# A change to a kernel

A Trainium2 kernel in raw Bass. Each change is traced through the code before it is run; then its result is given, and at the end why.

## The inputs

From the reference program:

~~~python
kernel_name = 'mk_xattn_ffn_d1_seqx_r8_7d802f'
~~~

The reference program's inputs, by name, type and shape:

~~~text
x: float32 [8, 56, 128]
ctx_768: float32 [8, 1500, 96]
L0_xattn_Wq: float32 [128, 512]
L0_xattn_Wk: float32 [96, 512]
L0_xattn_Wv: float32 [96, 512]
L0_xattn_Wout: float32 [512, 128]
L0_xattn_bout: float32 [128]
L0_ffn_clip_x: float32 [1]
L0_ffn_clip_down: float32 [1]
L0_ffn_w_gate: float32 [352, 128]
L0_ffn_w_up: float32 [352, 128]
L0_ffn_w_down: float32 [128, 352]
~~~

## The kernel

This version passes the check below. Parts that the changes do not touch are left out, as marked.

~~~python
import concourse.bass as bass
from concourse import mybir
from contextlib import ExitStack
F32 = mybir.dt.float32
F32R = mybir.dt.float32r
BF16 = mybir.dt.bfloat16
ACT = mybir.ActivationFunctionType
ALU = mybir.AluOpType
AX = mybir.AxisListType
B, S, D = 8, 56, 128
M, C = 1500, 96
H, DH = 8, 64
F = 352
KT = 125
T = M // KT
HQ = H * S
G = 4
GQ = HQ // G
MC = 500
NM = M // MC
CHUNKS = G * NM
PAIRS = B // 2
TOK = 2 * S
ALLTOK = B * S
LAG = 3
CTX_STEPS = (4, 6, 7, 9)
CHUNK_PLAN = (0, 2, 1, 2, 1, 2, 1, 2, 1)
FIRST_CHUNK_PLAN = (0, 0, 2, 2, 1, 2, 2, 1, 2)
DVE_HEADS = 2
RING = 4
SCALE = DH ** -0.5
EPS = 1e-5
QMAX = 127.0
ROUND = 1.5 * 2.0 ** 23
FT = [(0, 128), (128, 128), (256, 96)]
def program(nc, x_d, ctxT_d, ctx_d, wqT_d, wkT_d, wvT_d, wout_d, bout_d, clipx_d, clipd_d,
            wg_d, wu_d, wd_d, out_d):
    stack = ExitStack()
    with stack:
        def sb(name, shape, dt=F32):
            return stack.enter_context(nc.sbuf_tensor(name, shape, dt))
        def ps(name, cols=512, dt=F32):
            return stack.enter_context(nc.psum_tensor(name, [128, cols], dt))
        def sem(name):
            return stack.enter_context(nc.semaphore(name))
        ident = sb("ident", [128, 128])
# ... lines 47 to 66 left out
        xh = sb("xh", [TOK, PAIRS, D])
# ... lines 68 to 92 left out
        wt2 = sb("wt2", [128, 6 * D + F], BF16)
        wgT, wuT = sb("wgT", [D, F], BF16), sb("wuT", [D, F], BF16)
        wdT = sb("wdT", [128, 3, D], BF16)
        wmax = sb("wmax", [128, 7])
        wscale, winv = sb("wscale", [128, 7]), sb("winv", [128, 7])
        xmax = sb("xmax", [TOK, PAIRS])
        xmax1 = sb("xmax1", [TOK, 1])
        xs = sb("xs", [128, 3])
        xscale = sb("xscale", [128, 6])
        xhT = sb("xhT", [D, ALLTOK])
        xt1, xt2 = sb("xt1", [D, ALLTOK]), sb("xt2", [D, ALLTOK], BF16)
        xq = sb("xq", [D, ALLTOK], BF16)
        silu = sb("silu", [128, 3, ALLTOK])
        hh = sb("hh", [128, 3, ALLTOK])
        hmax = sb("hmax", [128, 3])
        hmax1 = sb("hmax1", [128, 1])
        hs = sb("hs", [128, 3])
        ht1, ht2 = sb("ht1", [128, 3, ALLTOK]), sb("ht2", [128, 3, ALLTOK], BF16)
        hq = sb("hq", [128, 3, ALLTOK], BF16)
        x1T, y = sb("x1T", [D, ALLTOK]), sb("y", [D, ALLTOK])
        warm = sb("warm", [1, 2])
        filler = sb("filler", [128, 1], BF16)
        q_full = [buf[0:C, j, S:ALLTOK] for buf in (silu, hh, ht1) for j in range(3)]
        p_s = [ps(f"p_s{i}") for i in range(2)]
        p_m = ps("p_m", NM * 512)
        p_o = [ps(f"p_o{i}") for i in range(2)]
        p_x = ps("p_x")
        p_mb = [p_m[:, 512 * i:512 * i + 512] for i in range(NM)]
        q_banks = [p_s[0], p_s[1], p_o[0], p_o[1]]
        g_banks = [p_s[0], p_s[1], p_x]
        u_banks = p_mb
        names = """x_loaded qk_loaded vo_loaded bias_loaded ffn_loaded ident_made consts_made
            ln_step pow_made xn_made xnT_made xnT_copied wqk_made wqk_copied wvo_made wvo_copied
            q_made q_hi_made q_lo_made ones_made q_copied
            ctxT_hi_made ctxT_lo_made ctx_hi_made ctx_lo_made
            max_scored chunk_max_made max_made scored exp_made lo_made pv_done norm_step attn_made
            projected x1_made ln2_step veps2_made pow2_made xh_made
            w_step w_step2 warm_made first_q_made first_q_lo_made last_q_lo_made filler_made row_made w_quantised wT_made wT_copied clip_exp clip_step
            xhT_made xhT_copied xmax_step xmax3_step xscale_made xmax_spread x_quantised gate_made up_made silu_made h_step
            hmax_ready hmax_spread h_step2 q_full_made last_attn_made x1T_made x1T_copied h_quantised y_made y_step out_stored act_warm""".split()
        sems = {n: sem(n) for n in names}
        s = type("Sems", (), sems)
        ctxT_loaded = [sem(f"ctxT_loaded{p}") for p in range(2)]
        ctx_loaded = [sem(f"ctx_loaded{p}") for p in range(2)]
        max_moved = [sem(f"max_moved{p}") for p in range(2)]
        block = stack.enter_context(nc.Block())
        def batches(eng, batch):
            batch(0, 0, 0, True, False)
            with eng.Fori(1, PAIRS) as i:
                batch(2 * i - 1, 1, i - 1, False, False)
                batch(2 * i, 0, i, False, False)
            batch(B - 1, 1, PAIRS - 1, False, True)
        @block.sync
        def _(sp):
            def load_ctx(b, par, half):
                sp.dma_start(ctxT_in[par][:, :], ctxT_d[bass.ds(b, 1), :, :].rearrange("o c m -> (o c) m"))\
                    .then_inc(ctxT_loaded[par], 16)
                sp.dma_start(ctx_in[par][:, :, :].rearrange("k t c -> k (t c)"),
                             ctx_d[bass.ds(b, 1), :, :].rearrange("o k n -> (o k) n"))\
                    .then_inc(ctx_loaded[par], 16)
            def move_max(b, par):
                for g in range(G):
                    sp.wait_ge(s.max_made, G * b + g + 1)
                    sp.dma_start(q_now[par][C:C + 1, g * GQ:(g + 1) * GQ].bitcast(F32),
                                 maxima[par][:, g:g + 1]).then_inc(max_moved[par], 16)
            sp.dma_start(x_in[:, :, :], x_d).then_inc(s.x_loaded, 16)
            sp.dma_start(wqT[:, :, :], wqT_d).then_inc(s.qk_loaded, 16)
            load_ctx(0, 0, 0)
            sp.wait_ge(s.qk_loaded, 32)
            load_ctx(1, 1, 0)
            sp.dma_start(wg[:, 0:2, :], wg_d[0:256, :].rearrange("(t p) h -> p t h", p=128)).then_inc(s.ffn_loaded, 16)
            sp.dma_start(wg[0:96, 2, :], wg_d[256:F, :]).then_inc(s.ffn_loaded, 16)
            sp.dma_start(wu[:, 0:2, :], wu_d[0:256, :].rearrange("(t p) h -> p t h", p=128)).then_inc(s.ffn_loaded, 16)
            sp.dma_start(wu[0:96, 2, :], wu_d[256:F, :]).then_inc(s.ffn_loaded, 16)
            sp.dma_start(wd[:, :], wd_d).then_inc(s.ffn_loaded, 16)
            def load_second_next(b, par, half):
                sp.wait_ge(s.ctxT_lo_made, b + 1)
                sp.wait_ge(s.ctx_lo_made, b + 1)
                load_ctx(b + 2, par, half)
            load_second_next(0, 0, 0)
            move_max(1, 1)
            with sp.Fori(1, PAIRS - 1) as i:
                load_second_next(2 * i - 1, 1, i)
                move_max(2 * i, 0)
                load_second_next(2 * i, 0, i)
                move_max(2 * i + 1, 1)
            load_second_next(B - 3, 1, 0)
            move_max(B - 2, 0)
            move_max(B - 1, 1)
            sp.wait_ge(s.y_step, 2)
            sp.dma_start(out_d, y[:, :]).then_inc(s.out_stored, 16)
            sp.wait_ge(s.out_stored, 16)
        @block.gpsimd
        def _(pool):
            pool.memset(ident[:, :], 0.0).then_inc(s.ident_made, 1)
            pool.wait_ge(s.ident_made, 1)
            pool.memset(minus_half[:, :], -0.5).then_inc(s.consts_made, 1)
            pool.wait_ge(s.consts_made, 1)
            pool.affine_select(out=ident[:, :], in_=ident[:, :], compare_op=ALU.not_equal, fill=1.0,
                               base=0, pattern=[[-1, 128]], channel_multiplier=1).then_inc(s.ident_made, 1)
            pool.wait_ge(s.ident_made, 2)
            pool.tensor_copy(ident16[:, :], ident[:, :]).then_inc(s.ident_made, 1)
            pool.wait_ge(s.ident_made, 3)
            def ones(p):
                pool.memset(ctxT_hi[p][C:C + 1, :].bitcast(F32), -1.0).then_inc(s.ones_made, 1)
                pool.wait_ge(s.ones_made, 2 * p + 1)
                pool.memset(ctx_hi[p][:, :, C:D].bitcast(F32), 1.0).then_inc(s.ones_made, 1)
                pool.wait_ge(s.ones_made, 2 * p + 2)
            ones(0)
            pool.wait_ge(s.ln_step, 3)
            pool.tensor_tensor(rstd[:, :], veps[:, :], minus_half[:, :], ALU.pow).then_inc(s.pow_made, 1)
            pool.wait_ge(s.pow_made, 1)
            ones(1)
            pool.wait_ge(s.ctxT_hi_made, 1)
            pool.tensor_tensor(ctxT_lo[0][:, :], ctxT_in[0][:, :], ctxT_hi[0][0:C, :], ALU.subtract)\
                .then_inc(s.ctxT_lo_made, 1)
            for h in range(H - DVE_HEADS):
                pool.wait_ge(s.q_full_made, h + 1)
                pool.tensor_tensor(q_lo[:, 1:B, h * S:(h + 1) * S],
                                   q_full[h].rearrange("p (b i) -> p b i", i=S),
                                   q_hi[:, 1:B, h * S:(h + 1) * S], ALU.subtract).then_inc(s.q_lo_made, 1)
            def batch(b, par, half, first, last):
                for t in range(T):
                    n = T * b + t
                    k = t % RING
                    pool.wait_ge(s.exp_made, 2 * n + 2)
                    pool.tensor_tensor(e_lo[:, k, :], e_full[:, k, :], e_hi[:, k, :], ALU.subtract)\
                        .then_inc(s.lo_made, 1)
                    if not first and not last and par == 0 and t == 8:
                        pool.wait_ge(s.veps2_made, half)
                        pool.tensor_tensor(rstd2[:, :], veps2[:, :], minus_half[:, 0:1], ALU.pow)\
                            .then_inc(s.pow2_made, 1)
            batches(pool, batch)
            pool.wait_ge(s.veps2_made, PAIRS)
            pool.tensor_tensor(rstd2[:, :], veps2[:, :], minus_half[:, 0:1], ALU.pow).then_inc(s.pow2_made, 1)
        @block.scalar
        def _(act):
# ... lines 230 to 242 left out
            act.wait_ge(s.xnT_made, 1)
            act.activation(xnT[:, 0:TOK], p_mb[2][:, 0:TOK], ACT.Copy).then_inc(s.xnT_copied, 1)
            for g in range(G):
                act.wait_ge(s.first_q_made, g + 1)
                act.activation(q_now[0][0:C, g * GQ:(g + 1) * GQ], q_banks[g][0:C, 0:GQ], ACT.Copy)\
                    .then_inc(s.q_copied, 1)
            act.wait_ge(s.xnT_made, 2)
            act.activation(xnT[:, TOK:ALLTOK], p_x[:, TOK:ALLTOK], ACT.Copy).then_inc(s.xnT_copied, 1)
            act.wait_ge(s.bias_loaded, 48)
            act.activation(sig127[:, :], clips[:, :], ACT.Exp, scale=-1.0).then_inc(s.clip_exp, 1)
            def row_copy(k, cols):
                act.wait_ge(s.row_made, k + 1)
                act.activation(q_now[0][C:C + 1, cols], p_x[C:C + 1, cols], ACT.Copy)\
                    .then_inc(max_moved[0], 8 * G)
            for h in range(H):
# ... lines 258 to 264 left out
                if h < H - DVE_HEADS:
                    act.activation(q_full[h], q_psum, ACT.Copy).then_inc(s.q_full_made, 1)
            act.wait_ge(s.q_hi_made, H)
            def copy_q(b, par):
                act.activation(q_now[par][0:C, :], q_hi[:, bass.ds(b, 1), :].rearrange("c o n -> c (o n)"),
                               ACT.Copy).then_inc(s.q_copied, 1)
            def split_ctx_hi(b, par, half, part):
                if part == 0:
                    act.wait_ge(ctx_loaded[par], 16 * half + 16)
                tiles = slice(part * 3, part * 3 + 3)
                act.activation(ctx_hi[par][:, tiles, 0:C], ctx_in[par][:, tiles, :], ACT.Copy)\
                    .then_inc(s.ctx_hi_made, 1)
            def batch(b, par, half, first, last):
                if not last and not first:
                    copy_q(b + 1, 1 - par)
                for t in range(T):
                    n = T * b + t
                    k = t % RING
                    if first and t == 1:
                        copy_q(b + 1, 1 - par)
                    if first and t in (2, 6):
                        part = t // 4
                        act.wait_ge(s.wvo_made, part + 1)
                        act.activation(wvo[:, 4 * part:4 * part + 4, :],
                                       p_x[0:C, 0:4 * D].rearrange("p (h c) -> p h c", c=D), ACT.Copy)\
                            .then_inc(s.wvo_copied, 1)
                    if not last and t in CTX_STEPS:
                        split_ctx_hi(b + 1, 1 - par, half + par, CTX_STEPS.index(t))
                    act.wait_ge(s.scored, n + 1)
                    if not (first and t < RING):
                        act.wait_ge(s.pv_done, n - RING + 1)
                    act.activation(e_hi[:, k, :], p_s[t % 2][0:KT, 0:HQ], ACT.Exp, scale=SCALE)\
                        .then_inc(s.exp_made, 1)
                    act.activation(e_full[:, k, :], p_s[t % 2][0:KT, 0:HQ], ACT.Exp, scale=SCALE)\
                        .then_inc(s.exp_made, 1)
            batches(act, batch)
            act.activation(warm[:, :], sig127[0:1, :], ACT.Silu).then_inc(s.act_warm, 1)
            act.wait_ge(s.xhT_made, 1)
            act.activation(xhT[:, :], p_s[1][:, 0:ALLTOK], ACT.Copy).then_inc(s.xhT_copied, 1)
            act.wait_ge(s.x1T_made, 1)
            act.activation(x1T[:, :], p_s[0][:, 0:ALLTOK], ACT.Copy).then_inc(s.x1T_copied, 1)
            act.wait_ge(s.xscale_made, 1)
            for f, (f0, fn) in enumerate(FT):
                act.wait_ge(s.gate_made, f + 1)
                act.activation(silu[0:fn, f, :], g_banks[f][0:fn, 0:ALLTOK], ACT.Silu,
                               scale=xscale[0:fn, f:f + 1]).then_inc(s.silu_made, 1)
        @block.vector
        def _(dve):
            dve.memset(filler[:, :], 0.0).then_inc(s.filler_made, 1)
            dve.memset(warm[:, :], 0.0).then_inc(s.warm_made, 1)
            dve.memset(hmax[:, :], 0.0)
            dve.memset(wmax[:, :], 1.0).then_inc(s.w_step, 1)
            dve.wait_ge(s.x_loaded, 16)
            for p in range(PAIRS):
                last = dve.bn_stats(stats[:, p, :], x_in[:, p, :])
            last.then_inc(s.ln_step, 1)
            dve.wait_ge(s.ln_step, 1)
            for p in range(PAIRS):
                last = dve.bn_aggr(mv[:, p, :], stats[:, p, :])
            last.then_inc(s.ln_step, 1)
            dve.wait_ge(s.ln_step, 2)
            dve.tensor_scalar(veps[:, :], mv[:, :, 1], EPS, None, ALU.add).then_inc(s.ln_step, 1)
            dve.wait_ge(s.ln_step, 3)
            dve.wait_ge(s.pow_made, 1)
            newton(dve, rstd[:, :], nt[:, :], veps[:, :], s.ln_step, 3)
            def split_ctxT_hi(b, par, half, first=False):
                dve.wait_ge(ctxT_loaded[par], 16 * half + 16)
                if not first:
                    dve.wait_ge(s.scored, T * (b - 1))
                dve.tensor_copy(ctxT_hi[par][0:C, :], ctxT_in[par][:, :]).then_inc(s.ctxT_hi_made, 1)
            for p in range(PAIRS):
                if p == 1:
                    split_ctxT_hi(0, 0, 0, True)
                dve.tensor_scalar(xn[:, p, :], x_in[:, p, :], mv[:, p, 0:1], rstd[:, p:p + 1],
                                  ALU.subtract, ALU.mult).then_inc(s.xn_made, 1)
            def split_ctxT_lo(b, par):
                dve.wait_ge(s.ctxT_hi_made, b + 1)
                dve.tensor_tensor(ctxT_lo[par][:, :], ctxT_in[par][:, :], ctxT_hi[par][0:C, :], ALU.subtract)\
                    .then_inc(s.ctxT_lo_made, 1)
            def split_ctx_lo(b, par):
                dve.wait_ge(s.ctx_hi_made, 4 * (b + 1))
                dve.tensor_tensor(ctx_lo[par][:, :, :], ctx_in[par][:, :, :], ctx_hi[par][:, :, 0:C],
                                  ALU.subtract).then_inc(s.ctx_lo_made, 1)
            def chunk(b, c):
                dve.wait_ge(s.max_scored, CHUNKS * b + c + 1)
                dve.reduce_max(chunk_max[:, c // NM, c % NM:c % NM + 1], p_mb[c % NM][0:GQ, 0:MC], AX.X)\
                    .then_inc(s.chunk_max_made, 1)
            def group(b, par, g):
                dve.wait_ge(s.chunk_max_made, CHUNKS * b + NM * g + NM)
                dve.reduce_max(maxima[par][:, g:g + 1], chunk_max[:, g, :], AX.X).then_inc(s.max_made, 1)
            def first_q_lo(g):
                dve.wait_ge(s.q_copied, g + 1)
                cols = slice(g * GQ, (g + 1) * GQ)
                dve.tensor_tensor(q_lo[:, 0, cols], q_banks[g][0:C, 0:GQ], q_now[0][0:C, cols], ALU.subtract)\
                    .then_inc(s.first_q_lo_made, 1)
# ... lines 360 to 371 left out
            for h in range(H - DVE_HEADS, H):
                dve.wait_ge(s.q_hi_made, h + 1)
                heads_q = slice(h * S, (h + 1) * S)
                dve.tensor_tensor(q_lo[:, 1:B, heads_q],
                                  q_banks[h % 4][0:C, S:ALLTOK].rearrange("p (b i) -> p b i", i=S),
                                  q_hi[:, 1:B, heads_q], ALU.subtract).then_inc(s.last_q_lo_made, 1)
            def normalise(b, par, step):
                done = 5 * b
                if step == 0:
                    dve.wait_ge(s.pv_done, T * b + T)
                    dve.transpose(den_t[:, :], p_o[par][C:128, 0:HQ]).then_inc(s.norm_step, 1)
                elif step == 1:
                    dve.wait_ge(s.norm_step, done + 1)
                    dve.reciprocal(inv_t[0:32, :], den_t[:, :].rearrange("p (k j) -> p k j", j=32)[:, :, 0])\
                        .then_inc(s.norm_step, 1)
                elif step == 2:
                    dve.wait_ge(s.norm_step, done + 2)
                    dve.tensor_copy(inv_t[32:64, :], inv_t[0:32, :]).then_inc(s.norm_step, 1)
                    dve.tensor_copy(inv_t[64:96, :], inv_t[0:32, :]).then_inc(s.norm_step, 1)
                elif step == 3:
                    dve.wait_ge(s.norm_step, done + 4)
                    dve.transpose(inv[:, :], inv_t[:, :].unsqueeze(2).to_broadcast([C, HQ // 32, 32]))\
                        .then_inc(s.norm_step, 1)
                else:
                    dve.wait_ge(s.norm_step, done + 5)
                    dve.tensor_tensor(attn[:, :, par, :], p_o[par][0:C, 0:HQ].rearrange("p (h i) -> p h i", i=S),
                                      inv[:, :].rearrange("p (h i) -> p h i", i=S), ALU.mult)\
                        .then_inc(s.attn_made, 1)
# ... lines 400 to 413 left out
            def residual(p, step):
# ... lines 415 to 427 left out
                else:
                    dve.wait_ge(s.ln2_step, 6 * p + 2)
                    dve.tensor_scalar(veps2[:, :], mv2[:, 1:2], EPS, None, ALU.add).then_inc(s.veps2_made, 1)
            def layernorm2(p):
                dve.wait_ge(s.pow2_made, p + 1)
                newton(dve, rstd2[:, :], nt2[:, :], veps2[:, :], s.ln2_step, 6 * p + 2)
                dve.tensor_scalar(xh[:, bass.ds(p, 1), :].rearrange("t o n -> t (o n)"), x1_now[:, :],
                                  mv2[:, 0:1], rstd2[:, :], ALU.subtract, ALU.mult).then_inc(s.xh_made, 1)
            def quantise_weights():
                dve.wait_ge(s.ffn_loaded, 80)
                for k, w in ((0, wg), (3, wu)):
                    dve.reduce_max(wmax[:, k:k + 2], w[:, 0:2, :], AX.X, apply_absolute_value=True)
                    dve.reduce_max(wmax[0:96, k + 2:k + 3], w[0:96, 2, :], AX.X, apply_absolute_value=True)
                dve.reduce_max(wmax[:, 6:7], wd[:, :], AX.X, apply_absolute_value=True).then_inc(s.w_step, 1)
                dve.wait_ge(s.w_step, 2)
                dve.tensor_scalar(wscale[:, :], wmax[:, :], 1.0 / QMAX, None, ALU.mult).then_inc(s.w_step, 1)
                dve.wait_ge(s.w_step, 3)
                dve.reciprocal(winv[:, :], wscale[:, :]).then_inc(s.w_step, 1)
                dve.wait_ge(s.w_step, 4)
                jobs = [(w[0:fn, f, :], q[0:fn, f, :], winv[0:fn, k + f:k + f + 1], slice((k + f) * D, (k + f + 1) * D))
                        for k, w, q in ((0, wg, wg_q), (3, wu, wu_q)) for f, (_, fn) in enumerate(FT)]
                jobs += [(wd[:, :], wd_q[:, :], winv[:, 6:7], slice(6 * D, 6 * D + F))]
                for w, q, r, cols in jobs:
                    dve.tensor_scalar(wt1[0:w.shape[0], cols], w, r, ROUND, ALU.mult, ALU.add).then_inc(s.w_step, 1)
                for n, (w, q, r, cols) in enumerate(jobs):
                    fn = w.shape[0]
                    dve.wait_ge(s.w_step, 5 + n)
                    dve.tensor_scalar(wt2[0:fn, cols], wt1[0:fn, cols], ROUND, QMAX, ALU.subtract, ALU.min)\
                        .then_inc(s.w_step2, 1)
                for n, (w, q, r, cols) in enumerate(jobs):
                    dve.wait_ge(s.w_step2, 1 + n)
                    dve.tensor_scalar(q, wt2[0:w.shape[0], cols], -QMAX - 1, None, ALU.max)\
                        .then_inc(s.w_quantised, 1)
            def copy_weights():
                src = p_x[:, :].bitcast(BF16)
                for k, dst in enumerate((wgT[:, :], wuT[:, :], wdT[:, :, :])):
                    dve.wait_ge(s.wT_made, k + 1)
                    if k < 2:
                        dve.tensor_copy(dst, src[:, 0:F]).then_inc(s.wT_copied, 1)
                    else:
                        dve.tensor_copy(dst[:, 0:2, :], src[:, 0:2 * D].rearrange("p (f n) -> p f n", n=D))
                        dve.tensor_copy(dst[0:96, 2, :], src[0:96, 2 * D:3 * D]).then_inc(s.wT_copied, 1)
            def batch(b, par, half, first, last):
                nxt, nhalf = b + 1, half + par
                if not last and not first:
                    split_ctxT_hi(nxt, 1 - par, nhalf)
                split_ctx_lo(b, par)
                if first:
                    dve.wait_ge(s.bias_loaded, 48)
                    dve.tensor_tensor(xb[:, :, :], x_in[:, :, :],
                                      bout[:, :].unsqueeze(1).to_broadcast([TOK, PAIRS, D]), ALU.add)
                    dve.wait_ge(s.clip_exp, 1)
                    dve.tensor_scalar(sig127[:, :], sig127[:, :], 1.0, QMAX, ALU.add, ALU.mult)\
                        .then_inc(s.clip_step, 1)
                    dve.wait_ge(s.clip_step, 1)
                    dve.reciprocal(sig127[:, :], sig127[:, :]).then_inc(s.attn_made, 1)
                if last:
                    for step in range(5):
                        normalise(b - 1, 1 - par, step)
                    quantise_weights()
                    copy_weights()
                    return
                for c in range(CHUNKS):
                    chunk(nxt, c)
                    if not first and 2 <= c <= 6:
                        normalise(b - 1, 1 - par, c - 2)
                    if not first and par == 0 and 8 <= c:
                        residual(half - 1, c - 8)
                    if c >= NM and c % NM == 0:
                        group(nxt, 1 - par, c // NM - 1)
                group(nxt, 1 - par, G - 1)
                split_ctxT_lo(nxt, 1 - par)
                if not first and par == 0:
                    layernorm2(half - 1)
            batches(dve, batch)
            dve.reduce_max(xmax[:, 0:3], xh[:, 0:3, :], AX.X, apply_absolute_value=True).then_inc(s.xmax3_step, 1)
            dve.wait_ge(s.xmax3_step, 1)
            dve.reduce_max(xmax[:, 2:3], xmax[:, 0:3], AX.X).then_inc(s.xmax_step, 1)
            normalise_last()
            for step in range(4):
                residual(PAIRS - 1, step)
            dve.wait_ge(s.ln2_step, 6 * PAIRS - 4)
            dve.tensor_scalar(x1_now[:, :], x1_now[:, :], mv2[:, 0:1], None, ALU.subtract).then_inc(s.xmax_step, 1)
            dve.wait_ge(s.xmax_step, 2)
            dve.reduce_max(xmax1[:, :], x1_now[:, :], AX.X, apply_absolute_value=True).then_inc(s.xmax_step, 1)
            dve.wait_ge(s.pow2_made, PAIRS)
            newton(dve, rstd2[:, :], nt2[:, :], veps2[:, :], s.ln2_step, 6 * (PAIRS - 1) + 2)
            dve.tensor_tensor(xmax[:, 3:4], xmax1[:, :], rstd2[:, :], ALU.mult).then_inc(s.xmax_step, 1)
            dve.tensor_scalar(xh[:, PAIRS - 1, :], x1_now[:, :], rstd2[:, :], None, ALU.mult).then_inc(s.xh_made, 1)
            dve.wait_ge(s.xmax_spread, 1)
            dve.reduce_max(xs[:, 0:1], p_mb[0][:, 0:2 * TOK], AX.X).then_inc(s.xmax_step, 1)
            dve.wait_ge(s.xmax_step, 5)
            dve.tensor_scalar(xs[:, 1:2], xs[:, 0:1], sig127[:, 0:1], None, ALU.mult).then_inc(s.xmax_step, 1)
            dve.wait_ge(s.xmax_step, 6)
            dve.reciprocal(xs[:, 2:3], xs[:, 1:2]).then_inc(s.xmax_step, 1)
            dve.tensor_scalar(xscale[:, :], wscale[:, 0:6], xs[:, 1:2], None, ALU.mult).then_inc(s.xscale_made, 1)
            dve.wait_ge(s.xmax_step, 7)
            dve.wait_ge(s.xhT_copied, 1)
            dve.tensor_scalar(xt1[:, :], xhT[:, :], xs[:, 2:3], ROUND, ALU.mult, ALU.add).then_inc(s.xmax_step, 1)
            dve.wait_ge(s.xmax_step, 8)
            dve.tensor_scalar(xt2[:, :], xt1[:, :], ROUND, QMAX, ALU.subtract, ALU.min).then_inc(s.xmax_step, 1)
            dve.wait_ge(s.xmax_step, 9)
            dve.tensor_scalar(xq[:, :], xt2[:, :], -QMAX - 1, None, ALU.max).then_inc(s.x_quantised, 1)
            for f, (_, fn) in enumerate(FT):
                dve.wait_ge(s.up_made, f + 1)
                dve.wait_ge(s.silu_made, f + 1)
                dve.scalar_tensor_tensor(hh[0:fn, f, :], u_banks[f][0:fn, 0:ALLTOK], xscale[0:fn, 3 + f:4 + f],
                                         silu[0:fn, f, :], ALU.mult, ALU.mult).then_inc(s.h_step, 1)
                dve.wait_ge(s.h_step, f + 1)
                last = dve.reduce_max(hmax[0:fn, f:f + 1], hh[0:fn, f, :], AX.X, apply_absolute_value=True)
            last.then_inc(s.h_step, 1)
            dve.wait_ge(s.h_step, 4)
            dve.reduce_max(hmax1[:, :], hmax[:, :], AX.X).then_inc(s.hmax_ready, 1)
            dve.wait_ge(s.hmax_spread, 1)
            dve.reduce_max(hs[:, 0:1], p_o[0][:, 0:128], AX.X).then_inc(s.h_step, 1)
            dve.wait_ge(s.h_step, 5)
            dve.tensor_scalar(hs[:, 1:2], hs[:, 0:1], sig127[:, 1:2], None, ALU.mult).then_inc(s.h_step, 1)
            dve.wait_ge(s.h_step, 6)
            dve.reciprocal(hs[:, 2:3], hs[:, 1:2]).then_inc(s.h_step, 1)
            dve.wait_ge(s.h_step, 7)
            for k, (fn, tiles) in enumerate(((128, slice(0, 2)), (96, slice(2, 3)))):
                dve.tensor_scalar(ht1[0:fn, tiles, :], hh[0:fn, tiles, :], hs[0:fn, 2:3], ROUND, ALU.mult, ALU.add)\
                    .then_inc(s.h_step, 1)
            dve.tensor_tensor(hs[:, 0:1], hs[:, 1:2], wscale[:, 6:7], ALU.mult).then_inc(s.y_step, 1)
            for k, (fn, tiles) in enumerate(((128, slice(0, 2)), (96, slice(2, 3)))):
                dve.wait_ge(s.h_step, 8 + k)
                dve.tensor_scalar(ht2[0:fn, tiles, :], ht1[0:fn, tiles, :], ROUND, QMAX, ALU.subtract, ALU.min)\
                    .then_inc(s.h_step2, 1)
            for k, (fn, tiles) in enumerate(((128, slice(0, 2)), (96, slice(2, 3)))):
                dve.wait_ge(s.h_step2, 1 + k)
                dve.tensor_scalar(hq[0:fn, tiles, :], ht2[0:fn, tiles, :], -QMAX - 1, None, ALU.max)\
                    .then_inc(s.h_quantised, 1)
            dve.wait_ge(s.y_made, 1)
            dve.wait_ge(s.x1T_copied, 1)
            dve.scalar_tensor_tensor(y[:, :], p_o[1][:, 0:ALLTOK], hs[:, 0:1], x1T[:, :], ALU.mult, ALU.add)\
                .then_inc(s.y_step, 1)
        @block.tensor
        def _(pe):
            def busy(n, bank):
                for _ in range(n):
                    pe.matmul(bank[:, :], filler[:, 0:1].to_broadcast([128, 128]), filler[:, 0:1].to_broadcast([128, 512]), start=True, stop=True)
            pe.wait_ge(s.filler_made, 1)
            busy(11, p_x)
            pe.wait_ge(s.qk_loaded, 32)
            for h in range(H):
# ... lines 573 to 577 left out
            pe.wait_ge(s.xn_made, 1)
            pe.transpose(p_mb[2][:, 0:TOK], xn[:, 0, :], ident[0:TOK, 0:TOK]).then_inc(s.xnT_made, 1)
            def max_chunk(b, par, c, first=False):
                g, k = c // NM, c % NM
                if c == 0:
                    pe.wait_ge(s.ctxT_hi_made, b + 1)
                if first or c == 0:
                    pe.wait_ge(s.q_copied, g + 1 if first else b + G)
                if not (first and c < NM):
                    pe.wait_ge(s.chunk_max_made, CHUNKS * b + c - NM + 1)
                pe.matmul(p_mb[k][0:GQ, 0:MC], q_now[par][0:C, g * GQ:(g + 1) * GQ],
                          ctxT_hi[par][0:C, k * MC:(k + 1) * MC], start=True, stop=True).then_inc(s.max_scored, 1)
            def scores(b, par, half, t, first):
                n = T * b + t
# ... lines 592 to 604 left out
                if first and t == 0:
                    pe.wait_ge(max_moved[0], 16 * G)
                pe.matmul(o, ctxT_hi[par][:, keys], q_now[par][:, :], start=False, stop=True).then_inc(s.scored, 1)
            def weighted(b, par, t, early=False):
                n = T * b + t
                k = t % RING
                if t == 0:
                    pe.wait_ge(s.ctx_lo_made, b + 1)
                    if early:
                        pe.wait_ge(s.last_q_lo_made, DVE_HEADS)
                    else:
                        pe.wait_ge(s.attn_made, b)
                pe.wait_ge(s.exp_made, 2 * n + 1)
                pe.matmul(p_o[par][:, 0:HQ], ctx_hi[par][:, t, :], e_hi[:, k, :], start=(t == 0), stop=False,
                          skip_group_check=True)
                pe.matmul(p_o[par][0:C, 0:HQ], ctx_lo[par][:, t, :], e_hi[:, k, :], start=False, stop=False,
                          skip_group_check=True)
                pe.wait_ge(s.lo_made, n + 1)
                pe.matmul(p_o[par][:, 0:HQ], ctx_hi[par][:, t, :], e_lo[:, k, :], start=False, stop=(t == T - 1),
                          skip_group_check=True).then_inc(s.pv_done, 1)
            def project(p, static=False):
                pe.wait_ge(s.attn_made, 2 * p + 3)
                for h in range(H):
                    last = pe.matmul(p_x[0:TOK, 0:D], attn[:, h, :, :].rearrange("c b i -> c (b i)"), wvo[:, h, :],
                                     start=(h == 0), stop=(h == H - 1))
                last.then_inc(s.projected, 1)
            def project_last(p):
                for h in range(H):
                    pe.wait_ge(s.last_attn_made, 1 + h // 4)
                    last = pe.matmul(p_x[0:TOK, 0:D], attn[:, h, :, :].rearrange("c b i -> c (b i)"), wvo[:, h, :],
                                     start=(h == 0), stop=(h == H - 1))
                last.then_inc(s.projected, 1)
            def weights_vo(k):
                if k == 0:
                    pe.wait_ge(s.vo_loaded, 32)
                else:
                    pe.wait_ge(s.wvo_copied, k)
                for j in range(4):
                    last = pe.matmul(p_x[0:C, j * D:(j + 1) * D], wvT[:, 4 * k + j, :], wout[:, 4 * k + j, :],
                                     start=True, stop=True)
                last.then_inc(s.wvo_made, 1)
            def transpose_weights(k):
                if k == 0:
                    pe.wait_ge(s.w_quantised, 7)
                else:
                    pe.wait_ge(s.wT_copied, k)
                o = p_x[:, :].bitcast(BF16)
                for f, (f0, fn) in enumerate(FT):
                    if k < 2:
                        last = pe.transpose(o[:, f0:f0 + fn], (wg_q, wu_q)[k][0:fn, f, :], ident16[0:fn, 0:fn])
                    else:
                        last = pe.transpose(o[0:fn, f * D:(f + 1) * D], wd_q[:, f0:f0 + fn], ident16[:, :])
                last.then_inc(s.wT_made, 1)
            def query(h):
                if h < 4:
                    pe.wait_ge(s.first_q_lo_made, h + 1)
                else:
                    pe.wait_ge(s.q_full_made, h - 3)
                pe.matmul(q_banks[h % 4][0:C, S:ALLTOK], wqk[:, h, :], xnT[:, S:ALLTOK], start=True, stop=True)\
                    .then_inc(s.q_made, 1)
            def row(g):
                return pe.matmul(p_x[C:C + 1, g * GQ:(g + 1) * GQ], maxima[0][:, g:g + 1], ident[0:GQ, 0:GQ],
                                 start=True, stop=True)
# ... lines 668 to 695 left out
            def batch(b, par, half, first, last):
                for t in range(T):
                    scores(b, par, half, t, first)
                    plan = FIRST_CHUNK_PLAN if first else CHUNK_PLAN
                    if not last:
                        for c in range(sum(plan[:t]), sum(plan[:t + 1])):
                            max_chunk(b + 1, 1 - par, c)
                    if not first and par == 0 and t == 6:
                        project(half - 1)
                    if first and t in (1, 5):
                        weights_vo(t // 4)
                    if last and t in (9, 10, 11):
                        transpose_weights(t - 9)
                    if t >= LAG:
                        weighted(b, par, t - LAG, early=first)
                    elif not first:
                        weighted(b - 1, 1 - par, T - LAG + t)
            batch(0, 0, 0, True, False)
            pe.wait_ge(s.q_lo_made, H - DVE_HEADS)
            pe.wait_ge(s.ones_made, 4)
            with pe.Fori(1, PAIRS) as i:
                batch(2 * i - 1, 1, i - 1, False, False)
                batch(2 * i, 0, i, False, False)
            batch(B - 1, 1, PAIRS - 1, False, True)
            for t in range(T - LAG, T):
                weighted(B - 1, 1, t)
            pe.wait_ge(s.xh_made, PAIRS - 1)
            for p in range(PAIRS - 1):
                pe.transpose(p_s[1][:, p * TOK:(p + 1) * TOK], xh[:, p, :], ident[0:TOK, 0:TOK])
                pe.transpose(p_s[0][:, p * TOK:(p + 1) * TOK], x1[:, p, :], ident[0:TOK, 0:TOK])
            pe.wait_ge(s.xmax_step, 1)
            pe.matmul(p_mb[0][:, 0:TOK], xmax[:, 2:3].to_broadcast([TOK, 128]), ident[0:TOK, 0:TOK],
                      start=True, stop=True)
            project_last(PAIRS - 1)
            pe.wait_ge(s.xmax_step, 4)
            pe.matmul(p_mb[0][:, TOK:2 * TOK], xmax[:, 3:4].to_broadcast([TOK, 128]), ident[0:TOK, 0:TOK],
                      start=True, stop=True).then_inc(s.xmax_spread, 1)
            pe.wait_ge(s.xh_made, PAIRS)
            pe.transpose(p_s[1][:, (PAIRS - 1) * TOK:PAIRS * TOK], xh[:, PAIRS - 1, :], ident[0:TOK, 0:TOK])\
                .then_inc(s.xhT_made, 1)
            pe.transpose(p_s[0][:, (PAIRS - 1) * TOK:PAIRS * TOK], x1[:, PAIRS - 1, :], ident[0:TOK, 0:TOK])\
                .then_inc(s.x1T_made, 1)
            pe.wait_ge(s.x1T_copied, 1)
            pe.wait_ge(s.x_quantised, 1)
            for f, (f0, fn) in enumerate(FT):
                pe.matmul(g_banks[f][0:fn, 0:ALLTOK], wgT[:, f0:f0 + fn], xq[:, :], start=True, stop=True)\
                    .then_inc(s.gate_made, 1)
                pe.matmul(u_banks[f][0:fn, 0:ALLTOK], wuT[:, f0:f0 + fn], xq[:, :], start=True, stop=True)\
                    .then_inc(s.up_made, 1)
            pe.wait_ge(s.hmax_ready, 1)
            pe.matmul(p_o[0][:, 0:128], hmax1[:, 0:1].to_broadcast([128, 128]), ident[:, :],
                      start=True, stop=True).then_inc(s.hmax_spread, 1)
            pe.wait_ge(s.h_quantised, 2)
            for f, (f0, fn) in enumerate(FT):
                last = pe.matmul(p_o[1][:, 0:ALLTOK], wdT[0:fn, f, :], hq[0:fn, f, :], start=(f == 0), stop=(f == 2))
            last.then_inc(s.y_made, 1)
def newton(dve, r, t, v, step, n):
    dve.tensor_tensor(t, r, r, ALU.mult).then_inc(step, 1)
    dve.wait_ge(step, n + 1)
    dve.tensor_tensor(t, t, v, ALU.mult).then_inc(step, 1)
    dve.wait_ge(step, n + 2)
    dve.tensor_scalar(t, t, -0.5, 1.5, ALU.mult, ALU.add).then_inc(step, 1)
    dve.wait_ge(step, n + 3)
    dve.tensor_tensor(r, r, t, ALU.mult).then_inc(step, 1)
    dve.wait_ge(step, n + 4)
def kernel(x, ctx_768, L0_xattn_Wq, L0_xattn_Wk, L0_xattn_Wv, L0_xattn_Wout, L0_xattn_bout,
# ... lines 762 to 782 left out
    args = [nc.dram_tensor(k, v.shape, mybir.dt.from_np(v.dtype), kind="ExternalInput").ap() for k, v in arrays.items()]
    out = nc.dram_tensor("out_d", (D, ALLTOK), F32, kind="ExternalOutput").ap()
# ... lines 785 to 789 left out
~~~

## The check

Each version is built for the chip and then run in the instruction-level simulator with its race detector on. The run must end, and the outputs must be finite and agree with the reference within bounds. A version can fail by a data race, a semaphore race, a deadlock, NaN or inf, wrong values, a read of memory that it has not written, or a refusal by the build. The simulator fills memory that was never written with NaN and refuses most reads of bytes that still belong to an earlier tile.

## Change 1, to the kernel above

~~~diff
--- before.py
+++ after.py
@@ -32,6 +32,7 @@
 EPS = 1e-5
 QMAX = 127.0
 ROUND = 1.5 * 2.0 ** 23
+HALVES = [slice(0, ALLTOK // 2), slice(ALLTOK // 2, ALLTOK)]
 FT = [(0, 128), (128, 128), (256, 96)]
 def program(nc, x_d, ctxT_d, ctx_d, wqT_d, wkT_d, wvT_d, wout_d, bout_d, clipx_d, clipd_d,
             wg_d, wu_d, wd_d, out_d):
@@ -99,7 +100,7 @@
         xmax1 = sb("xmax1", [TOK, 1])
         xs = sb("xs", [128, 3])
         xscale = sb("xscale", [128, 6])
-        xhT = sb("xhT", [D, ALLTOK])
+        rounding = sb("rounding", [128, 2])
         xt1, xt2 = sb("xt1", [D, ALLTOK]), sb("xt2", [D, ALLTOK], BF16)
         xq = sb("xq", [D, ALLTOK], BF16)
         silu = sb("silu", [128, 3, ALLTOK])
@@ -121,6 +122,7 @@
         q_banks = [p_s[0], p_s[1], p_o[0], p_o[1]]
         g_banks = [p_s[0], p_s[1], p_x]
         u_banks = p_mb
+        y_banks = [p_o[0], p_o[1]]
         names = """x_loaded qk_loaded vo_loaded bias_loaded ffn_loaded ident_made consts_made
             ln_step pow_made xn_made xnT_made xnT_copied wqk_made wqk_copied wvo_made wvo_copied
             q_made q_hi_made q_lo_made ones_made q_copied
@@ -128,7 +130,7 @@
             max_scored chunk_max_made max_made scored exp_made lo_made pv_done norm_step attn_made
             projected x1_made ln2_step veps2_made pow2_made xh_made
             w_step w_step2 warm_made first_q_made first_q_lo_made last_q_lo_made filler_made row_made w_quantised wT_made wT_copied clip_exp clip_step
-            xhT_made xhT_copied xmax_step xmax3_step xscale_made xmax_spread x_quantised gate_made up_made silu_made h_step
+            xhT_made xhT_copied xmax_step xmax3_step xscale_made xmax_spread x_quantised x_raised h_raised h_made hs_made gate_made up_made silu_made h_step
             hmax_ready hmax_spread h_step2 q_full_made last_attn_made x1T_made x1T_copied h_quantised y_made y_step out_stored act_warm""".split()
         sems = {n: sem(n) for n in names}
         s = type("Sems", (), sems)
@@ -180,8 +182,8 @@
             move_max(B - 2, 0)
             move_max(B - 1, 1)
             sp.wait_ge(s.y_step, 2)
-            sp.dma_start(out_d, y[:, :]).then_inc(s.out_stored, 16)
-            sp.wait_ge(s.out_stored, 16)
+            sp.dma_start(out_d[:, HALVES[0]], y[:, HALVES[0]]).then_inc(s.out_stored, 16)
+            sp.wait_ge(s.out_stored, 32)
         @block.gpsimd
         def _(pool):
             pool.memset(ident[:, :], 0.0).then_inc(s.ident_made, 1)
@@ -298,21 +300,41 @@
                     act.activation(e_full[:, k, :], p_s[t % 2][0:KT, 0:HQ], ACT.Exp, scale=SCALE)\
                         .then_inc(s.exp_made, 1)
             batches(act, batch)
+            for k, dst in enumerate((wgT[:, :], wuT[:, :], wdT[:, :, :])):
+                src = p_mb[k].bitcast(BF16)
+                act.wait_ge(s.wT_made, k + 1)
+                if k < 2:
+                    act.activation(dst, src[:, 0:F], ACT.Copy).then_inc(s.wT_copied, 1)
+                else:
+                    act.activation(dst[:, 0:2, :], src[:, 0:2 * D].rearrange("p (f n) -> p f n", n=D), ACT.Copy)
+                    act.activation(dst[0:96, 2, :], src[0:96, 2 * D:3 * D], ACT.Copy).then_inc(s.wT_copied, 1)
             act.activation(warm[:, :], sig127[0:1, :], ACT.Silu).then_inc(s.act_warm, 1)
-            act.wait_ge(s.xhT_made, 1)
-            act.activation(xhT[:, :], p_s[1][:, 0:ALLTOK], ACT.Copy).then_inc(s.xhT_copied, 1)
             act.wait_ge(s.x1T_made, 1)
             act.activation(x1T[:, :], p_s[0][:, 0:ALLTOK], ACT.Copy).then_inc(s.x1T_copied, 1)
+            def raised(t1, t2, src, scale, count):
+                act.activation(t1, src, ACT.Identity, bias=rounding[0:src.shape[0], 0:1], scale=scale).then_inc(count, 1)
+                act.wait_ge(count, 1)
+                act.activation(t2, t1, ACT.Relu, bias=rounding[0:src.shape[0], 1:2]).then_inc(count, 1)
+            act.wait_ge(s.xmax_step, 7)
+            others = HALVES[1]
+            raised(xt1[:, others], xt2[:, others], p_s[1][:, others], xs[:, 2:3], s.x_raised)
             act.wait_ge(s.xscale_made, 1)
             for f, (f0, fn) in enumerate(FT):
                 act.wait_ge(s.gate_made, f + 1)
                 act.activation(silu[0:fn, f, :], g_banks[f][0:fn, 0:ALLTOK], ACT.Silu,
                                scale=xscale[0:fn, f:f + 1]).then_inc(s.silu_made, 1)
+            act.wait_ge(s.h_made, 2)
+            act.wait_ge(s.hs_made, 1)
+            raised(ht1[:, 1, :], ht2[:, 1, :], hh[:, 1, :], hs[:, 2:3], s.h_raised)
+            act.wait_ge(s.y_step, 3)
+            act.dma_start(out_d[:, HALVES[1]], y[:, HALVES[1]]).then_inc(s.out_stored, 16)
         @block.vector
         def _(dve):
             dve.memset(filler[:, :], 0.0).then_inc(s.filler_made, 1)
             dve.memset(warm[:, :], 0.0).then_inc(s.warm_made, 1)
             dve.memset(hmax[:, :], 0.0)
+            dve.memset(rounding[:, 0:1], ROUND)
+            dve.memset(rounding[:, 1:2], QMAX + 1 - ROUND)
             dve.memset(wmax[:, :], 1.0).then_inc(s.w_step, 1)
             dve.wait_ge(s.x_loaded, 16)
             for p in range(PAIRS):
@@ -458,15 +480,6 @@
                     dve.wait_ge(s.w_step2, 1 + n)
                     dve.tensor_scalar(q, wt2[0:w.shape[0], cols], -QMAX - 1, None, ALU.max)\
                         .then_inc(s.w_quantised, 1)
-            def copy_weights():
-                src = p_x[:, :].bitcast(BF16)
-                for k, dst in enumerate((wgT[:, :], wuT[:, :], wdT[:, :, :])):
-                    dve.wait_ge(s.wT_made, k + 1)
-                    if k < 2:
-                        dve.tensor_copy(dst, src[:, 0:F]).then_inc(s.wT_copied, 1)
-                    else:
-                        dve.tensor_copy(dst[:, 0:2, :], src[:, 0:2 * D].rearrange("p (f n) -> p f n", n=D))
-                        dve.tensor_copy(dst[0:96, 2, :], src[0:96, 2 * D:3 * D]).then_inc(s.wT_copied, 1)
             def batch(b, par, half, first, last):
                 nxt, nhalf = b + 1, half + par
                 if not last and not first:
@@ -485,7 +498,6 @@
                     for step in range(5):
                         normalise(b - 1, 1 - par, step)
                     quantise_weights()
-                    copy_weights()
                     return
                 for c in range(CHUNKS):
                     chunk(nxt, c)
@@ -521,46 +533,61 @@
             dve.wait_ge(s.xmax_step, 6)
             dve.reciprocal(xs[:, 2:3], xs[:, 1:2]).then_inc(s.xmax_step, 1)
             dve.tensor_scalar(xscale[:, :], wscale[:, 0:6], xs[:, 1:2], None, ALU.mult).then_inc(s.xscale_made, 1)
+            own, others = HALVES
             dve.wait_ge(s.xmax_step, 7)
-            dve.wait_ge(s.xhT_copied, 1)
-            dve.tensor_scalar(xt1[:, :], xhT[:, :], xs[:, 2:3], ROUND, ALU.mult, ALU.add).then_inc(s.xmax_step, 1)
+            dve.wait_ge(s.xhT_made, 1)
+            dve.tensor_scalar(xt1[:, own], p_s[1][:, own], xs[:, 2:3], ROUND, ALU.mult, ALU.add).then_inc(s.xmax_step, 1)
             dve.wait_ge(s.xmax_step, 8)
-            dve.tensor_scalar(xt2[:, :], xt1[:, :], ROUND, QMAX, ALU.subtract, ALU.min).then_inc(s.xmax_step, 1)
+            dve.tensor_scalar(xt2[:, own], xt1[:, own], ROUND, QMAX, ALU.subtract, ALU.min).then_inc(s.xmax_step, 1)
             dve.wait_ge(s.xmax_step, 9)
-            dve.tensor_scalar(xq[:, :], xt2[:, :], -QMAX - 1, None, ALU.max).then_inc(s.x_quantised, 1)
-            for f, (_, fn) in enumerate(FT):
+            dve.tensor_scalar(xq[:, own], xt2[:, own], -QMAX - 1, None, ALU.max)
+            dve.wait_ge(s.x_raised, 2)
+            dve.tensor_scalar(xq[:, others], xt2[:, others], QMAX + 1, QMAX, ALU.subtract, ALU.min).then_inc(s.x_quantised, 1)
+            def multiply(f):
+                fn = FT[f][1]
                 dve.wait_ge(s.up_made, f + 1)
                 dve.wait_ge(s.silu_made, f + 1)
                 dve.scalar_tensor_tensor(hh[0:fn, f, :], u_banks[f][0:fn, 0:ALLTOK], xscale[0:fn, 3 + f:4 + f],
-                                         silu[0:fn, f, :], ALU.mult, ALU.mult).then_inc(s.h_step, 1)
-                dve.wait_ge(s.h_step, f + 1)
-                last = dve.reduce_max(hmax[0:fn, f:f + 1], hh[0:fn, f, :], AX.X, apply_absolute_value=True)
-            last.then_inc(s.h_step, 1)
-            dve.wait_ge(s.h_step, 4)
+                                         silu[0:fn, f, :], ALU.mult, ALU.mult).then_inc(s.h_made, 1)
+            def largest(f):
+                fn = FT[f][1]
+                dve.wait_ge(s.h_made, f + 1)
+                return dve.reduce_max(hmax[0:fn, f:f + 1], hh[0:fn, f, :], AX.X, apply_absolute_value=True)
+            multiply(0)
+            multiply(1)
+            largest(0)
+            multiply(2)
+            largest(1)
+            largest(2).then_inc(s.h_step, 1)
+            dve.wait_ge(s.h_step, 1)
             dve.reduce_max(hmax1[:, :], hmax[:, :], AX.X).then_inc(s.hmax_ready, 1)
             dve.wait_ge(s.hmax_spread, 1)
             dve.reduce_max(hs[:, 0:1], p_o[0][:, 0:128], AX.X).then_inc(s.h_step, 1)
-            dve.wait_ge(s.h_step, 5)
+            dve.wait_ge(s.h_step, 2)
             dve.tensor_scalar(hs[:, 1:2], hs[:, 0:1], sig127[:, 1:2], None, ALU.mult).then_inc(s.h_step, 1)
-            dve.wait_ge(s.h_step, 6)
-            dve.reciprocal(hs[:, 2:3], hs[:, 1:2]).then_inc(s.h_step, 1)
-            dve.wait_ge(s.h_step, 7)
-            for k, (fn, tiles) in enumerate(((128, slice(0, 2)), (96, slice(2, 3)))):
-                dve.tensor_scalar(ht1[0:fn, tiles, :], hh[0:fn, tiles, :], hs[0:fn, 2:3], ROUND, ALU.mult, ALU.add)\
+            dve.wait_ge(s.h_step, 3)
+            dve.reciprocal(hs[:, 2:3], hs[:, 1:2]).then_inc(s.hs_made, 1)
+            dve.wait_ge(s.hs_made, 1)
+            for k, f in enumerate((0, 2)):
+                fn = FT[f][1]
+                dve.tensor_scalar(ht1[0:fn, f, :], hh[0:fn, f, :], hs[0:fn, 2:3], ROUND, ALU.mult, ALU.add)\
                     .then_inc(s.h_step, 1)
             dve.tensor_tensor(hs[:, 0:1], hs[:, 1:2], wscale[:, 6:7], ALU.mult).then_inc(s.y_step, 1)
-            for k, (fn, tiles) in enumerate(((128, slice(0, 2)), (96, slice(2, 3)))):
-                dve.wait_ge(s.h_step, 8 + k)
-                dve.tensor_scalar(ht2[0:fn, tiles, :], ht1[0:fn, tiles, :], ROUND, QMAX, ALU.subtract, ALU.min)\
+            for k, f in enumerate((0, 2)):
+                fn = FT[f][1]
+                dve.wait_ge(s.h_step, 4 + k)
+                dve.tensor_scalar(ht2[0:fn, f, :], ht1[0:fn, f, :], ROUND, QMAX, ALU.subtract, ALU.min)\
                     .then_inc(s.h_step2, 1)
-            for k, (fn, tiles) in enumerate(((128, slice(0, 2)), (96, slice(2, 3)))):
-                dve.wait_ge(s.h_step2, 1 + k)
-                dve.tensor_scalar(hq[0:fn, tiles, :], ht2[0:fn, tiles, :], -QMAX - 1, None, ALU.max)\
-                    .then_inc(s.h_quantised, 1)
-            dve.wait_ge(s.y_made, 1)
-            dve.wait_ge(s.x1T_copied, 1)
-            dve.scalar_tensor_tensor(y[:, :], p_o[1][:, 0:ALLTOK], hs[:, 0:1], x1T[:, :], ALU.mult, ALU.add)\
-                .then_inc(s.y_step, 1)
+            dve.wait_ge(s.h_step2, 1)
+            dve.tensor_scalar(hq[:, 0, :], ht2[:, 0, :], -QMAX - 1, None, ALU.max).then_inc(s.h_quantised, 1)
+            dve.wait_ge(s.h_raised, 2)
+            dve.tensor_scalar(hq[:, 1, :], ht2[:, 1, :], QMAX + 1, QMAX, ALU.subtract, ALU.min).then_inc(s.h_quantised, 1)
+            dve.wait_ge(s.h_step2, 2)
+            dve.tensor_scalar(hq[0:96, 2, :], ht2[0:96, 2, :], -QMAX - 1, None, ALU.max).then_inc(s.h_quantised, 1)
+            for k, cols in enumerate(HALVES):
+                dve.wait_ge(s.y_made, k + 1)
+                dve.scalar_tensor_tensor(y[:, cols], y_banks[k][:, 0:ALLTOK // 2], hs[:, 0:1], x1T[:, cols],
+                                         ALU.mult, ALU.add).then_inc(s.y_step, 1)
         @block.tensor
         def _(pe):
             def busy(n, bank):
@@ -644,11 +671,7 @@
                                      start=True, stop=True)
                 last.then_inc(s.wvo_made, 1)
             def transpose_weights(k):
-                if k == 0:
-                    pe.wait_ge(s.w_quantised, 7)
-                else:
-                    pe.wait_ge(s.wT_copied, k)
-                o = p_x[:, :].bitcast(BF16)
+                o = p_mb[k].bitcast(BF16)
                 for f, (f0, fn) in enumerate(FT):
                     if k < 2:
                         last = pe.transpose(o[:, f0:f0 + fn], (wg_q, wu_q)[k][0:fn, f, :], ident16[0:fn, 0:fn])
@@ -704,8 +727,6 @@
                         project(half - 1)
                     if first and t in (1, 5):
                         weights_vo(t // 4)
-                    if last and t in (9, 10, 11):
-                        transpose_weights(t - 9)
                     if t >= LAG:
                         weighted(b, par, t - LAG, early=first)
                     elif not first:
@@ -717,16 +738,21 @@
                 batch(2 * i - 1, 1, i - 1, False, False)
                 batch(2 * i, 0, i, False, False)
             batch(B - 1, 1, PAIRS - 1, False, True)
+            pe.wait_ge(s.w_quantised, 7)
             for t in range(T - LAG, T):
+                transpose_weights(t - (T - LAG))
                 weighted(B - 1, 1, t)
             pe.wait_ge(s.xh_made, PAIRS - 1)
             for p in range(PAIRS - 1):
                 pe.transpose(p_s[1][:, p * TOK:(p + 1) * TOK], xh[:, p, :], ident[0:TOK, 0:TOK])
                 pe.transpose(p_s[0][:, p * TOK:(p + 1) * TOK], x1[:, p, :], ident[0:TOK, 0:TOK])
+            pe.wait_ge(s.wT_copied, 3)
             pe.wait_ge(s.xmax_step, 1)
             pe.matmul(p_mb[0][:, 0:TOK], xmax[:, 2:3].to_broadcast([TOK, 128]), ident[0:TOK, 0:TOK],
                       start=True, stop=True)
+            busy(4, p_mb[1])
             project_last(PAIRS - 1)
+            busy(12, p_mb[1])
             pe.wait_ge(s.xmax_step, 4)
             pe.matmul(p_mb[0][:, TOK:2 * TOK], xmax[:, 3:4].to_broadcast([TOK, 128]), ident[0:TOK, 0:TOK],
                       start=True, stop=True).then_inc(s.xmax_spread, 1)
@@ -735,6 +761,7 @@
                 .then_inc(s.xhT_made, 1)
             pe.transpose(p_s[0][:, (PAIRS - 1) * TOK:PAIRS * TOK], x1[:, PAIRS - 1, :], ident[0:TOK, 0:TOK])\
                 .then_inc(s.x1T_made, 1)
+            busy(6, p_mb[1])
             pe.wait_ge(s.x1T_copied, 1)
             pe.wait_ge(s.x_quantised, 1)
             for f, (f0, fn) in enumerate(FT):
@@ -742,13 +769,18 @@
                     .then_inc(s.gate_made, 1)
                 pe.matmul(u_banks[f][0:fn, 0:ALLTOK], wuT[:, f0:f0 + fn], xq[:, :], start=True, stop=True)\
                     .then_inc(s.up_made, 1)
+            busy(12, p_o[1])
             pe.wait_ge(s.hmax_ready, 1)
             pe.matmul(p_o[0][:, 0:128], hmax1[:, 0:1].to_broadcast([128, 128]), ident[:, :],
                       start=True, stop=True).then_inc(s.hmax_spread, 1)
-            pe.wait_ge(s.h_quantised, 2)
+            busy(8, p_o[1])
             for f, (f0, fn) in enumerate(FT):
-                last = pe.matmul(p_o[1][:, 0:ALLTOK], wdT[0:fn, f, :], hq[0:fn, f, :], start=(f == 0), stop=(f == 2))
-            last.then_inc(s.y_made, 1)
+                pe.wait_ge(s.h_quantised, f + 1)
+                for k, cols in enumerate(HALVES):
+                    last = pe.matmul(y_banks[k][:, 0:ALLTOK // 2], wdT[0:fn, f, :], hq[0:fn, f, cols],
+                                     start=(f == 0), stop=(f == 2))
+                    if f == 2:
+                        last.then_inc(s.y_made, 1)
 def newton(dve, r, t, v, step, n):
     dve.tensor_tensor(t, r, r, ALU.mult).then_inc(step, 1)
     dve.wait_ge(step, n + 1)
~~~

### Trace

1. The hunks, in order.
- `HALVES`: ALLTOK = 448, so columns 0:224 and 224:448.
- SBUF `xhT` is removed; `rounding` [128, 2] is added.
- `y_banks = [p_o[0], p_o[1]]`.
- New semaphores `x_raised h_raised h_made hs_made`.
- SP stores `y[:, 0:224]` and waits `out_stored` 32.
- ACT: weight copies from `p_mb[k]`; the `xhT` copy is removed; `raised` reads `p_s[1][:, 224:448]`, later `hh[:, 1, :]`; second store on the ACT queue.
- DVE: two `rounding` memsets; `copy_weights` and its call are removed.
- DVE tail: `xt1` is read straight from `p_s[1][:, 0:224]`; `h_step` recounted; `y` in two halves.
- PE: `transpose_weights` writes `p_mb[k]`, loses its waits and moves behind the last batch; new wait `wT_copied` 3; `busy` on `p_mb[1]` and `p_o[1]`; down projection into `y_banks`.

2. Weight transposes into `p_mb[k]`. Does a `chunk` read of the bank still run? The last batch issues no `max_chunk`. The last chunks of batch 7 are reduced on DVE in batch 6. DVE reaches `quantise_weights` after `group(nxt, 1 - par, G - 1)`, which waits `chunk_max_made` 12·7+9+3 = 96, all chunks. `pe.wait_ge(s.w_quantised, 7)` therefore covers those reads. The removed `wT_copied, k` wait guarded the shared `p_x`; each k now has its own 2 KiB bank, 352 bf16 columns of 1024.

3. ACT weight copies. Each waits `wT_made` k+1, attached to the last transpose. They follow `batches(act, batch)`. Can PE and ACT block each other? PE needs `exp_made` and `lo_made` for `weighted(7, 1, 9..11)`, which ACT produces before these copies, and DVE quantises without waiting on later PE work. No cycle forms. The next write to `p_mb[0]` and the `busy(4, p_mb[1])` stand behind `pe.wait_ge(s.wT_copied, 3)`. That wait also covers the reads of `wgT`, `wuT`, `wdT`. bf16 reads of PSUM by ACT with an SBUF output are legal operands.

4. The p_s[1] bank, writers. PE writes columns 0:336 with three transposes after `xh_made` 3. It writes columns 336:448 with `pe.transpose(p_s[1][:, (PAIRS - 1) * TOK:PAIRS * TOK], ...)`, which increments `xhT_made` to 1. The next transpose, into `p_s[0]`, increments `x1T_made` to 1.

5. ACT read of p_s[1]. The wait `act.wait_ge(s.xhT_made, 1)` is removed. Is columns 224:448 still ordered after its write? ACT waits `x1T_made` 1 before the `x1T` copy. The Trainium skill, "PSUM — Partial Sum Buffer", states that matmuls start and complete in program order. The `x1T_made` transpose is issued after the `xhT_made` one, so this wait covers the write. The scale `xs[:, 2:3]` is covered by `xmax_step` 7: increments run reduce (1), subtract (2), `xmax1` (3), `xmax[:, 3:4]` (4), `xs[:, 0:1]` (5), `xs[:, 1:2]` (6), reciprocal (7).

6. DVE read of p_s[1] beside the ACT read. The DVE lines are `dve.wait_ge(s.xmax_step, 7)`, `dve.wait_ge(s.xhT_made, 1)`, then `dve.tensor_scalar(xt1[:, own], p_s[1][:, own], ...)`. The ACT lines are `act.wait_ge(s.xmax_step, 7)`, then `act.activation(t1, src, ACT.Identity, ...)` with `src = p_s[1][:, others]`.
- `p_s[1]` is [128, 512] fp32, 2 KiB per partition: one bank. DVE reads bytes 0:896 and ACT bytes 896:1792, both over partitions 0:128, all four quadrants.
- Does any wait order the two reads? ACT's gate is the value 7; DVE's read is the increment to 8, which ACT never waits for. DVE's only wait on ACT here is `x_raised` 2, placed after its own read.
- Both engines are released by the same reciprocal and by the same pair of PE transposes. On ACT only the `x1T` copy stands ahead, on DVE only the `xscale` multiply.
- The Trainium skill, "PSUM — Partial Sum Buffer", states that two different engines on one bank × quadrant raise a collision error, a ScalarE read with a VectorE read included, and at disjoint columns too. Its rule is to guard by bank, not by address.
The two reads are unordered on every schedule. This is a PSUM bank conflict. The old code avoided it through one reader, ACT, and `xhT_copied`.

7. Values of `raised`. `rounding[:, 1:2]` = 128 − 12582912 = −12582784, exact in fp32. Identity gives x·scale + ROUND, which rounds to an integer r. Relu gives max(r + 128, 0), exact in bf16 up to 256; larger values stay at or above 256. DVE then forms min(v − 128, 127), which equals the clamp to [−128, 127]. The memsets precede the `w_step` increment and many later DVE increments that ACT waits on, `xmax_step` 7 among them, so `rounding` is written before its first read. The write to `xt1[:, 224:448]` and its reread are separated by `act.wait_ge(count, 1)`.

8. Gate matmul f = 1 overwrites `p_s[1]`. PE waits `x_quantised` 1, incremented after DVE waited `xmax_step` 9 and `x_raised` 2. Both reads of the bank are finished by then. `xq[:, own]` has no increment of its own, but the following DVE instruction carries it.

9. `busy(6, p_mb[1])` touches bank 1 of `p_m` while DVE reads `p_mb[0]`: separate banks. `busy(12, p_o[1])` follows the gate matmuls. The last reader of `p_o[1]` is `normalise_last`, left out; PE has by then waited `x_quantised`, which DVE increments later in its stream.

10. Counts in the h section. `h_step`: `largest(2)` 1, `hs[:, 0:1]` 2, `hs[:, 1:2]` 3, `ht1` tiles 4 and 5; waits 1, 2, 3, 4, 5 match. `h_made` 1..3 matches `largest(f)`. ACT reads `hh[:, 1, :]` after `h_made` 2 and `hs[:, 2:3]` after `hs_made` 1. `h_quantised` runs f = 0, 1, 2 in the order PE waits.

11. Down projection. `p_o[0]` is read by the `hs` reduce before `h_quantised` 1. Each half has its own bank and its own start flag at f = 0. `y_made` 1 marks the last write of `p_o[0]`; DVE reads it while PE finishes `p_o[1]`, a different bank. The removed `dve.wait_ge(s.x1T_copied, 1)` is replaced by PE's wait on `x1T_copied` ahead of `y_made`.

12. Stores. `y_step`: 1 from `hs`, 2 and 3 from the halves. SP waits 2, ACT waits 3. `out_stored` reaches 32 only when both DMAs land, and no wait at 16 remains.

13. Weighing. Counts, values and the new banks close. One fault remains, in step 6: ACT and DVE read disjoint halves of the single bank `p_s[1]` with no semaphore between them. The lack of order holds on every schedule. The residual doubt is whether the detector reports two reads of disjoint columns; the check names PSUM bank conflicts among data races. The forecast is failure by a data race on that bank.

Verdict before the run: it fails with a data race (chance of passing: 27 in 100).

### Result

The version failed with a data race.

~~~text
PsumBankConflict: PSUM bank conflict (core 0): DVE READ(p_s1) and the earlier Activation READ(p_s1) both use PSUM bank 1, partitions 0-31, and nothing orders them: the earlier instruction is Activation instruction #268 and engine DVE is only synchronized with Activation instructions through #265.
Prior Instruction I-825 : ACT Activation wait:S[xmax_step]>=7 out=[dt.float32@xt1_set+224:[[448, 128], [1, 224]]] in=[dt.float32@p_s1_set+224:[[512, 128], [1, 224]], dt.float32@rounding_set:[[2, 128], [1, 1]], dt.float32@xs_set+2:[[3, 128], [1, 1]], 0] func=ActivationFunctionType.Identity  update:S[x_raised]++1
Current Instruction I-1327 : DVE TensorScalarPtr wait:S[xhT_made]>=1 out=[dt.float32@xt1_set:[[448, 128], [1, 224]]] in=[dt.float32@p_s1_set:[[512, 128], [1, 224]], dt.float32@xs_set+2:[[3, 128], [1, 1]], 12582912] op0=AluOpType.mult reverse0=False op1=AluOpType.add reverse1=False apply_transpose=False is_tensor_scalar_addr=False is_scalar_tensor_tensor=False is_tensor_tensor_scan=False negate_second_output=False  update:S[xmax_step]++1
~~~

## Trying a fix

Step 6 found this. I-825 is ACT's Identity read of `p_s[1][:, others]`, released at `xmax_step` 7. I-1327 is DVE's read of `p_s[1][:, own]`, known to follow Activation only through #265, before #268. DVE's existing increment to 8 can order them.

~~~diff
--- before.py
+++ after.py
@@ -316,5 +316,5 @@
                 act.wait_ge(count, 1)
                 act.activation(t2, t1, ACT.Relu, bias=rounding[0:src.shape[0], 1:2]).then_inc(count, 1)
-            act.wait_ge(s.xmax_step, 7)
+            act.wait_ge(s.xmax_step, 8)
             others = HALVES[1]
             raised(xt1[:, others], xt2[:, others], p_s[1][:, others], xs[:, 2:3], s.x_raised)
~~~

The increment to 8 is attached to DVE's read of `p_s[1]`, so ACT reads the bank only afterwards; `xs[:, 2:3]` and `rounding` stay covered. DVE reaches 8 without waiting for `x_raised`, so no cycle forms, and the increment to 9 follows the counted ones. Gate f = 1 still waits for both reads through `x_quantised`. The remaining risk is a later fault in the h section or stores that this stop hid, though their printed counts close. Chance of passing: 88 in 100.

The patched version passed the check.

The patched version passed the check; it was not run on a chip. The run confirms that ScalarE's wait for `xmax_step` 8 orders the two reads of `p_s[1]` and that no second fault was hidden. The patch cures the fault and keeps both halves of the change. It gives up the overlap of those two reads. The reverse order, a VectorE wait for `x_raised` 1 before its read, is another place to mend, but was not run.

## Why change 1 failed

The rule comes from the Trainium skill, "PSUM — Partial Sum Buffer": two engines may not use one bank and quadrant at once, reads and disjoint columns included. In the kernel before the change ScalarE alone read this result from PSUM, and VectorE took the SBUF copy `xhT` after `xhT_copied`. A run of the failing version on the chip could go wrong too: that page reports a collision error and mostly wrong read data when such reads overlap (not run on a chip).

The trace in hindsight. Step 6 decided it, and its finding holds. The result settles the doubt in step 13: the detector does report two reads of disjoint columns. The order that the message does report, through Activation #265, comes by way of TensorE: the transpose that raises `xhT_made` follows `pe.wait_ge(s.wT_copied, 3)`, which orders VectorE behind ScalarE's weight copies, and these precede I-825. Step 9 rested on the left-out `normalise_last`. Three side remarks are false, without weight for the verdict. In step 2 the transposes for `wdT` fill 384 bf16 columns (3 × 128), not 352. In step 3 ACT produces `exp_made` only; `lo_made` comes from GpSimd, which waits on `exp_made`. In step 13 the printed check names a data race but does not name PSUM bank conflicts.

To carry over. When a change splits the reading of one PSUM result between ScalarE and VectorE by columns, check whether both halves lie in the same bank and quadrant; if so, they need separate banks or quadrants, or an order between the two reads: semaphore waits, directly or through another engine, or a draining barrier of both engines.
